# A change to a kernel

A Trainium2 kernel in raw Bass. Each change is traced through the code before it is run; then its result is given, and at the end why.

## The inputs

From the reference program:

~~~python
kernel_name = 'mk_seq_postln_d1_jaxref_r8_73e5c8'
~~~

The reference program's inputs, by name, type and shape:

~~~text
L0_attn_x: float32 [2, 1024, 256]
L0_attn_w_dkv: float32 [256, 64]
L0_attn_w_kr: float32 [256, 64]
L0_attn_w_uk: float32 [64, 2048]
L0_attn_w_uv: float32 [64, 2048]
L0_attn_w_dq: float32 [256, 192]
L0_attn_w_qr: float32 [192, 1024]
L0_attn_w_uq: float32 [192, 2048]
L0_attn_w_o: float32 [2048, 256]
L0_ffn_w1: float32 [682, 256]
L0_ffn_w3: float32 [682, 256]
L0_ffn_w2: float32 [256, 682]
~~~

## The kernel

This version passes the check below. Parts that the changes do not touch are left out, as marked.

~~~python
import math
from contextlib import ExitStack
import numpy as np
import concourse.bass as bass
from concourse import mybir
B, S, D = 2, 1024, 256
H, DR, DN, DV = 16, 64, 128, 128
KVR, QR = 64, 192
HID = 682
THETA = 10000.0
EPS = 1e-5
P = 128
QT = S // P
KT = S // P
KC = D // P
PAIRS = H // 2
HALF = S // 2
GROUPS = 4
HT = -(-HID // P)
# ... lines 20 to 23 left out
TILES = 4 * 4
EXP0, PT0, LO0, PV0, OUT0, ROW0, Y0, STORED0, READ0 = 2, 4, 2, 1, 1, 1, 2, 1, 1
# ... lines 26 to 31 left out
def build(nc, x, w_dkv, w_kr, w_uk, w_uv, w_dq, w_qr, w_uq, w_o, w1, w3, w2, cos, sin, out):
    F = mybir.dt.float32
    R = mybir.dt.float32r
    F16 = mybir.dt.float16
    I32 = mybir.dt.int32
    ALU = mybir.AluOpType
    ACT = mybir.ActivationFunctionType
    AX = mybir.AxisListType
    SCALE = 1.0 / math.sqrt(DR + DN)
    x_v = x.rearrange("b (t p) d -> b p t d", p=P)
# ... lines 42 to 47 stand in the diff
            return ctx.enter_context(nc.semaphore(name))
        def sb(stack, name, shape, dt):
            return stack.enter_context(nc.sbuf_tensor(name, shape, dt))
        base = -(-nc.sbuf_base // 64) * 64
        arena = sb(ctx, "arena", [P, (nc.sbuf_usable_end - base) // 4 - 32], F)
        top = [0]
        def lay(start, *tensors):
            made, at = [], start
            for name, shape, dt in tensors:
                made.append(nc.alloc_sbuf_tensor_at(name, shape, dt, offset=base + at))
# ... lines 58 to 69 stand in the diff
            ("minus_half", [P, 4], F),
            ("nmax", [P, 4], F), ("den", [P, 2, 2, 4], F), ("rden", [P, 2, 2, 4], F),
# ... lines 72 to 83 stand in the diff
        (PT_hi, PT_lo), _ = lay(SHARED_AT, ("PT_hi", [P, 2, 2, KT, HALF], F16), ("PT_lo", [P, 2, 2, KT, HALF], F16))
        (xq, xT, tcos, tsin, wkr, wkv, wdq, wdq_b), WORK_AT = lay(
            SHARED_AT, ("xq", [P, QT, D], F), ("xT", [P, KC, S], F), ("tcos", [P, S], F), ("tsin", [P, S], F),
            ("wkr", [P, KC, DR], F), ("wkv", [P, KC, P], F), ("wdq", [P, KC, P], F),
            ("wdq_b", [P, KC, 2, QR - P], F))
        (cq_hi, cq_lo, cq_s), MUL_AT = lay(
            WORK_AT, ("cq_hi", [P, S], R), ("cq_lo", [P, S], R),
            ("cq_s", [P, S], R))
# ... lines 92 to 105 stand in the diff
        (ones, asum), AT = lay(AT, ("ones", [P, P], F), ("asum", [P, 4], F))
        assert AT <= HEAD_AT
        (tern,), AT = lay(HEAD_AT, ("tern", [P, W], R))
        (below,), AT = lay(AT, ("below", [P, HT * D], F))
        assert AT <= SHARED_AT
        (w13, w2n, wT, AT_sb), _ = lay(
            WORK_AT, ("w13", [P, 2, HT, D], F), ("w2n", [P, KC, HT * P], F), ("wT", [P, 2, QR + 2 * KVR], F),
            ("AT", [P, 2, 2, P], F))
        ff = (w13[:, 0, :, :].rearrange("p t d -> p (t d)"), w13[:, 1, :, :].rearrange("p t d -> p (t d)"),
              w2n[:, :, :].rearrange("p t h -> p (t h)"))
        assert top[0] <= 4 * arena.shape[1], (top[0], 4 * arena.shape[1])
        Sa = ctx.enter_context(nc.psum_tensor("Sa", [P, S], F))
        Sb = ctx.enter_context(nc.psum_tensor("Sb", [P, S], F))
        Ta = ctx.enter_context(nc.psum_tensor("Ta", [P, HALF], F))
        Tb = ctx.enter_context(nc.psum_tensor("Tb", [P, HALF], F))
        Oa = ctx.enter_context(nc.psum_tensor("Oa", [P, HALF], F))
        Ob = ctx.enter_context(nc.psum_tensor("Ob", [P, HALF], F))
        SS, TS, OS = (Sa, Sb), (Ta, Tb), (Oa, Ob)
        SQ = (Sa[:, 0:HALF], Sa[:, HALF:S], Sb[:, 0:HALF], Sb[:, HALF:S])
        Y_BANKS = (SQ[2], SQ[3], SQ[2], SQ[3], SQ[2], SQ[3], Ta[:, :], Tb[:, :])
        FF = (SQ[2], SQ[3], Ta[:, :], Tb[:, :])
        held = sem("held")
        const_ready = sem("const_ready")
        w_qk_in = (sem("w_qk_in0"), sem("w_qk_in1"))
        w_o_in = (sem("w_o_in0"), sem("w_o_in1"), sem("w_o_in2"))
# ... lines 131 to 137 stand in the diff
        ff_tern, ff_ps, ff_sb, ff_out = sem("ff_tern"), sem("ff_ps"), sem("ff_sb"), sem("ff_out")
        proj_in = sem("proj_in")
        w_small = sem("w_small")
        xT_ps, xT_sb = sem("xT_ps"), sem("xT_sb")
        kv_ps, cqa_ps, cqb_ps = sem("kv_ps"), sem("cqa_ps"), sem("cqb_ps")
        k_lat, k_step, k_hi = sem("k_lat"), sem("k_step"), sem("k_hi")
        v_ps, v_hi = sem("v_ps"), sem("v_hi")
        cq_hid, cq_lod = sem("cq_hid"), sem("cq_lod")
        q_ps, rope_mul, rope_sum, lat_out = sem("q_ps"), sem("rope_mul"), sem("rope_sum"), sem("lat_out")
        turned_out = (sem("even_out"), sem("odd_out"))
        q_split_hi, q_split_lo = sem("q_split_hi"), sem("q_split_lo")
        scores_ready, max_ready, exp_done = sem("scores_ready"), sem("max_ready"), sem("exp_done")
# ... lines 150 to 156 stand in the diff
        h_ps, silu_done, gate_done = sem("h_ps"), sem("silu_done"), sem("gate_done")
        ghi_done, glo_done, y_ps, y_res = sem("ghi_done"), sem("glo_done"), sem("y_ps"), sem("y_res")
        y_ready, y_out, y_stored = sem("y_ready"), sem("y_out"), sem("y_stored")
        y_read = sem("y_read")
        block = ctx.enter_context(nc.Block())
        def hold(eng, s, value):
            eng.wait_ge(s, value)
            eng.sem_inc(held, 1)
        @block.sync
        def _(sp):
            def absorbed_weights(part, heads):
                cols = slice(heads[0] * DN, heads[1] * DN)
                sp.dma_start(wuq_a[:, cols], w_uq[0:P, cols]).then_inc(w_qk_in[part], 16)
                sp.dma_start(wuq_b[:, cols], w_uq[P:QR, cols]).then_inc(w_qk_in[part], 16)
                sp.dma_start(wuk[:, cols], w_uk[:, cols]).then_inc(w_qk_in[part], 16)
                sp.dma_start(wuv[:, cols], w_uv[:, cols]).then_inc(w_qk_in[part], 16)
            def output_weights(part, heads):
                sp.dma_start(wo[:, heads[0]:heads[1], :], wo_v[:, heads[0]:heads[1], :]).then_inc(w_o_in[part], 16)
# ... lines 175 to 179 left out
            sp.wait_ge(pad_ready, 3)
            for i, w in enumerate((w1, w3)):
                sp.dma_start(w13[:, i, 0:HT - 1, :],
                             w[0:(HT - 1) * P, :].rearrange("(t p) d -> p t d", p=P)).then_inc(w_ff_in, 16)
                sp.dma_start(w13[0:LAST, i, HT - 1, :], w[(HT - 1) * P:HID, :]).then_inc(w_ff_in, 16)
            sp.dma_start(w2n[:, :, 0:HID], w2.rearrange("(t p) h -> p t h", p=P)).then_inc(w_ff_in, 16)
            sp.dma_start(wqr[:, 0, :], w_qr[0:P, :]).then_inc(w_qr_in, 16)
            sp.dma_start(wqr[0:64, 1, :], w_qr[P:QR, :]).then_inc(w_qr_in, 16)
            sp.dma_start(wqr[64:128, 1, :], w_qr[P:QR, :]).then_inc(w_qr_in, 16)
            with sp.Fori(0, B) as b:
                sp.wait_ge(pv_done, b * 2 * PAIRS + PV0)
                sp.dma_start(xq[:, :, :], x_v[b]).then_inc(proj_in, 16)
                for kc in range(KC):
                    rows = slice(kc * P, (kc + 1) * P)
                    sp.dma_start(wkr[:, kc, :], w_kr[rows, :]).then_inc(proj_in, 16)
                    sp.dma_start(wkv[:, kc, DR:P], w_dkv[rows, :]).then_inc(proj_in, 16)
                    sp.dma_start(wdq[:, kc, :], w_dq[rows, 0:P]).then_inc(proj_in, 16)
                    for a in range(2):
                        sp.dma_start(wdq_b[:, kc, a, :], w_dq[rows, P:QR]).then_inc(proj_in, 16)
# ... lines 199 to 206 stand in the diff
                        sp.wait_ge(rope_sum, b * 2 * GROUPS + 2 * g + j + 1)
# ... lines 208 to 216 stand in the diff
        @block.gpsimd
        def _(pool):
            nc.gpsimd.memset(ident[:, :], 0.0).then_inc(const_ready, 1)
            nc.gpsimd.memset(ones[:, :], 1.0).then_inc(const_ready, 1)
            nc.gpsimd.memset(minus_half[:, :], -0.5).then_inc(const_ready, 1)
            pool.wait_ge(const_ready, 3)
            nc.gpsimd.affine_select(out=ident[:, :], in_=ident[:, :], compare_op=ALU.not_equal, fill=1.0, base=0,
                                    pattern=[[-1, P]], channel_multiplier=1).then_inc(const_ready, 1)
            for i in range(2):
                nc.gpsimd.memset(w13[:, i, HT - 1, :], 0.0).then_inc(pad_ready, 1)
            nc.gpsimd.memset(w2n[:, :, HID:HT * P], 0.0).then_inc(pad_ready, 1)
            pool.sem_inc(y_stored, STORED0)
            with pool.Fori(0, B) as b:
                def split_low(tile, pair, a):
                    pool.wait_ge(q_split_hi, pair * 2 + a + 1)
                    nc.gpsimd.tensor_tensor(Q_lo[:, a, :], QO[:, tile, :], Q_hi[:, a, :].bitcast(F),
                                            ALU.subtract).then_inc(q_split_lo, 1)
                for g in range(GROUPS):
                    for j, op in enumerate((ALU.subtract, ALU.add)):
# ... lines 236 to 238 left out
                        nc.gpsimd.tensor_tensor(turned[:, j, :], qmul[:, 2 * j, :], qmul[:, 2 * j + 1, :],
                                                op).then_inc(rope_sum, 1)
                    if g == 1:
                        for a in range(2):
                            split_low(a, b * PAIRS, a)
                def widen(group, h):
                    hold(pool, rden_ready, group + 1)
# ... lines 246 to 256 stand in the diff
                pair_pool(0, True, False)
                with pool.Fori(1, PAIRS - 1) as p:
# ... lines 259 to 264 stand in the diff
                                            ALU.pow).then_inc(ln_pow, 1)
                for h in range(2):
                    power(h, b * 4 + h + 1)
                def low_part(h, t):
                    pool.wait_ge(ghi_done, b * 2 * HT + HT * h + t + 1)
                    nc.gpsimd.tensor_tensor(g_lo[:, t, :], gate[:, t % 2, :], g_hi[:, t, :].bitcast(F),
# ... lines 271 to 277 stand in the diff
                low_part(1, 1)
                power(0, b * 4 + 3)
                for t in range(2, HT):
                    low_part(1, t)
                    if t == 3:
                        store(0)
                power(1, b * 4 + 4)
                store(1)
                pool.wait_ge(y_out, b * 32 + 32)
                pool.sem_inc(y_stored, 1)
        @block.scalar
        def _(act_):
            def copy(o, i, scale=1.0):
                return nc.scalar.activation(o, i, ACT.Copy, scale=scale)
            act_.sem_inc(exp_done, EXP0)
            act_.sem_inc(row_ready, ROW0)
            def weights_out(h):
                act_.wait_ge(wt_ps, h + 1)
                if h >= 2:
                    act_.wait_ge(prod_ps, h - 1)
                copy(wT[:, h % 2, :], TS[h % 2][:, 0:QR + 2 * KVR]).then_inc(wt_sb, 1)
            def products_out(j):
                act_.wait_ge(prod_ps, 2 * j + 2)
                if j >= 2:
                    act_.wait_ge(back_ps, j - 1)
                bank = OS[j % 2]
                copy(AT_sb[:, j % 2, 0, :], bank[:, 0:P])
                copy(AT_sb[:, j % 2, 1, :].rearrange("p (c r) -> p c r", c=2),
                     bank[:, P:QR].unsqueeze(1).broadcast_to([P, 2, QR - P])).then_inc(at_sb, 1)
            def product_high(j):
                act_.wait_ge(back_ps, j + 1)
                tile = 4 * (j // 2) + 2 + j % 2
                copy(Wq_hi[:, tile, :, :], SQ[j % 2][:, 0:256].rearrange("p (c m) -> p c m", c=2)).then_inc(prod_hi, 1)
# ... lines 311 to 316 left out
            def rotary_high(j, c):
                act_.wait_ge(w_qr_in, 48)
                src = wqr[:, c, :].rearrange("p (g m two) -> p two g m", two=2, m=P)[:, j]
                copy(Wq_hi[:, j::4, c, :], src).then_inc(qr_hi, 1)
            weights_out(0)
            weights_out(1)
            for h in range(H):
# ... lines 324 to 327 left out
                if h in (9, 10):
                    absolute_sum(h - 8)
                if h >= 12:
                    rotary_high((h - 12) // 2, h % 2)
                if h + 2 < H:
                    weights_out(h + 2)
            product_high(PAIRS - 1)
# ... lines 335 to 340 stand in the diff
                act_.wait_ge(proj_in, b * 208 + 208)
                copy(wkv[:, :, 0:DR].rearrange("p c (two i) -> p c two i", two=2),
                     wkr[:, :, :].rearrange("p c (i two) -> p c two i", two=2)).then_inc(w_small, 1)
                for n in range(4):
                    act_.wait_ge(xT_ps, b * 4 + n + 1)
                    copy(xT[:, n % 2, n // 2 * HALF:(n // 2 + 1) * HALF], (Oa[:, :], Ob[:, :], SQ[0], SQ[1])[n]).then_inc(xT_sb, 1)
# ... lines 347 to 358 stand in the diff
                def split_high(tile, pair, a, free):
                    if free is not None:
# ... lines 361 to 368 stand in the diff
                        act_.wait_ge(q_ps, b * 4 * GROUPS + 4 * g + 3 + i)
                        for n in range(2):
                            for a in range(2):
                                bank = (TS, OS)[i][n]
                                copy(QO[64:128, 4 * g + 2 * i + a, n * HALF:(n + 1) * HALF],
                                     bank[64 * a:64 * a + 64, :]).then_inc(lat_out, 1)
                    if g == 1:
# ... lines 376 to 379 left out
                        for a in range(2):
                            split_high(a, b * PAIRS, a, None)
                def exponent(tile, n):
                    act_.wait_ge(max_ready, tile + 1)
                    act_.wait_ge(pt_ps, tile * 2 + 2)
                    nc.scalar.activation(probs[:, n % 2, :], SS[n % 2][:, :], ACT.Exp, bias=nmax[:, n % 4:n % 4 + 1],
                                         accum_out=den[:, n // 8 % 2, n // 4 % 2, n % 4:n % 4 + 1]).then_inc(exp_done, 1)
# ... lines 387 to 391 left out
                def row_out(group):
                    act_.wait_ge(row_ps, group + 1)
                    act_.wait_ge(out_ready, group + 1)
                    copy(rden_row[:, :], Ob[:, :]).then_inc(row_ready, 1)
                def pair_act(p, first, last):
                    pair = b * PAIRS + p
# ... lines 398 to 420 left out
                def silu(h, t):
# ... lines 422 to 426 left out
                    nc.scalar.activation(act[:, t % 2, :], bank, ACT.Silu, scale=ffs[:, 0:1]).then_inc(silu_done, 1)
                def gate_high(h, t):
                    act_.wait_ge(gate_done, b * 2 * HT + HT * h + t + 1)
                    if h == 1 and t == 0:
                        act_.wait_ge(y_ps, b * 8 + 4)
                    copy(g_hi[:, t, :], gate[:, t % 2, :]).then_inc(ghi_done, 1)
# ... lines 433 to 442 left out
                for t in range(2, HT):
                    silu(1, t)
                    gate_high(1, t)
        @block.vector
        def _(dve):
            dve.sem_inc(pt_lo, LO0)
            dve.sem_inc(out_ready, OUT0)
            dve.sem_inc(y_ready, Y0)
# ... lines 451 to 461 stand in the diff
                dve.wait_ge(ff_step, 1)
                nc.vector.tensor_scalar(ffs[:, 3:6], ffs[:, 0:3], 0.5, None, ALU.mult).then_inc(ff_step, 1)
                nc.vector.tensor_tensor(ffs[:, 6:7], ffs[:, 1:2], ffs[:, 2:3], ALU.mult).then_inc(ff_step, 1)
                dve.wait_ge(ff_step, 3)
            def ternary_weight(i):
                if i:
                    dve.wait_ge(ff_tern, i)
                nc.vector.tensor_scalar(below[:, :], ff[i], -1.0, ffs[:, 3 + i:4 + i], ALU.mult, ALU.is_gt).then_inc(ff_step, 1)
                dve.wait_ge(ff_step, 4 + i)
                nc.vector.scalar_tensor_tensor(ff[i], ff[i], ffs[:, 3 + i:4 + i], below[:, :], ALU.is_gt,
                                               ALU.subtract).then_inc(ff_tern, 1)
            for j in range(PAIRS):
                product_low(j)
                if j == 3:
                    dve.wait_ge(w_ff_in, 80)
                    dve.wait_ge(pad_ready, 3)
                    nc.vector.tensor_reduce(asum[:, 0:1], ff[0], AX.X, ALU.add,
# ... lines 479 to 482 left out
                    ternary_weight(j - 5)
            for j in range(2):
                for c in range(2):
                    dve.wait_ge(qr_hi, 2 * j + c + 1)
                    src = wqr[:, c, :].rearrange("p (g m two) -> p two g m", two=2, m=P)[:, j]
                    nc.vector.tensor_tensor(Wq_lo[:, j::4, c, :], src, Wq_hi[:, j::4, c, :].bitcast(F),
# ... lines 489 to 494 stand in the diff
                nc.vector.tensor_tensor(kmul[0:32, 1, :], Sa[32:64, :], tsin[32:64, :], ALU.mult).then_inc(k_step, 1)
                dve.wait_ge(k_step, K0 + 2)
                nc.vector.tensor_tensor(Kf[0:32, :], kmul[0:32, 0, :], kmul[0:32, 1, :], ALU.subtract).then_inc(k_step, 1)
                nc.vector.tensor_tensor(Kf[32:64, :], kmul[32:64, 0, :], kmul[32:64, 1, :], ALU.add).then_inc(k_step, 1)
                dve.wait_ge(cq_hid, b * 3 + 1)
                nc.vector.scalar_tensor_tensor(cq_lo[:, :], Sb[:, :], SCALE, cq_hi[:, :].bitcast(F), ALU.mult,
                                               ALU.subtract).then_inc(cq_lod, 1)
                dve.wait_ge(cq_hid, b * 3 + 3)
                for n in range(2):
                    low = cq_s[64:128, n * HALF:(n + 1) * HALF]
                    nc.vector.scalar_tensor_tensor(low, TS[n][64:128, :], SCALE, low.bitcast(F), ALU.mult,
                                                   ALU.subtract).then_inc(cq_lod, 1)
# ... lines 507 to 510 left out
                nc.vector.tensor_scalar(vscale[64:128, 1:2], vscale[64:128, 0:1], 1e-30, None, ALU.max).then_inc(k_step, 1)
# ... lines 512 to 515 left out
                nc.vector.reciprocal(vscale[64:128, 2:3], vscale[64:128, 0:1]).then_inc(k_step, 1)
                nc.vector.tensor_scalar(vscale[64:128, 3:4], vscale[64:128, 0:1], 1.0 / (PROB_UP * VAL_UP), None,
                                        ALU.mult).then_inc(k_step, 1)
                dve.wait_ge(k_step, K0 + 9)
                nc.vector.tensor_copy(vscale[0:64, 3:4], vscale[64:128, 3:4])
                nc.vector.tensor_scalar(kmul[64:128, 0, :], Kf[64:128, :], vscale[64:128, 2:3], VAL_UP, ALU.mult,
                                        ALU.mult).then_inc(k_step, 1)
                dve.wait_ge(k_hi, b + 1)
                nc.vector.tensor_tensor(K_lo[:, :], Kf[:, :], K_hi[:, :].bitcast(F), ALU.subtract).then_inc(k_step, 1)
                dve.wait_ge(v_hi, b + 1)
                nc.vector.tensor_tensor(V_lo[:, :, :], Oa[:, :].rearrange("p (k c) -> p k c", k=KT), V_hi[:, :, :],
                                        ALU.subtract).then_inc(cq_lod, 1)
                dve.wait_ge(k_step, K0 + 11)
                for g in range(GROUPS):
                    for j, (tile, table, dst) in enumerate(((0, tcos, 0), (0, tsin, 2), (1, tsin, 1), (1, tcos, 3))):
# ... lines 531 to 534 left out
                        nc.vector.tensor_tensor(qmul[:, dst, :], SS[tile][:, :], table[:, :], ALU.mult).then_inc(rope_mul, 1)
                def maximum(tile, n):
                    dve.wait_ge(scores_ready, tile + 1)
                    nc.vector.tensor_reduce(nmax[:, n % 4:n % 4 + 1], SS[n % 2][:, :], AX.X, ALU.max,
                                            negate=True).then_inc(max_ready, 1)
                def transposed_low(tile, n):
                    for j in range(2):
                        dve.wait_ge(pt_hi, tile * 2 + j + 1)
                        place = (slice(None), 1 - n // 8, n // 4 % 2, slice(4 * j, 4 * j + 4), slice(n % 4 * P, n % 4 * P + P))
                        nc.vector.scalar_tensor_tensor(PT_lo[place], TS[j][:, :].rearrange("p (k q) -> p k q", k=4),
                                                       PROB_UP, PT_hi[place], ALU.mult, ALU.subtract).then_inc(pt_lo, 1)
                def reciprocal(group, h):
                    dve.wait_ge(exp_done, EXP0 + group * 8 + 8)
                    nc.vector.reciprocal(rden[:, h], den[:, h]).then_inc(rden_ready, 1)
# ... lines 549 to 555 stand in the diff
                    t0 = pair * TILES
                    for n in range(TILES):
                        h = n // 8
                        if n % 8 == 0:
                            if not first:
                                normalise(pair * 2 + h - 2, p * 2 - 2, h)
                            if not (first and h == 0):
                                reciprocal(pair * 2 + h - 1, 1 - h)
                        if not (last and n >= TILES - 2):
                            maximum(t0 + n + 2, n + 2)
                        transposed_low(t0 + n, n)
                for n in range(2):
                    maximum(b * PAIRS * TILES + n, n)
# ... lines 569 to 572 left out
                pair_dve(PAIRS - 1, False, True)
                group = b * PAIRS * 2 + 2 * PAIRS
                normalise(group - 2, 2 * PAIRS - 2, 0)
                reciprocal(group - 1, 1)
                def statistics(t, n):
                    nc.vector.bn_stats(stats[:, t, :], tok(res, t)).then_inc(att_res, 1)
                    hold(dve, att_res, n + 2)
                    nc.vector.bn_aggr(mv[:, t, :], stats[:, t, :]).then_inc(att_res, 1)
                def add_eps(h, n):
                    dve.wait_ge(att_res, n)
                    nc.vector.tensor_scalar(ve[:, 4 * h:4 * h + 4], mv[:, 4 * h:4 * h + 4, 1], EPS, None,
                                            ALU.add).then_inc(ln_step, 1)
                A0 = b * 48
# ... lines 586 to 592 stand in the diff
                def first_norm(h):
                    dve.wait_ge(ln_pow, b * 4 + h + 1)
# ... lines 595 to 601 stand in the diff
                def x1_low(h):
                    for c in range(KC):
                        dve.wait_ge(x1T_hid, b * 4 + 2 * h + c + 1)
                        nc.vector.tensor_tensor(x1T_lo[h][:, c, :], TS[c][:, :], x1T_hi[h][:, c, :].bitcast(F),
                                                ALU.subtract).then_inc(x1T_lod, 1)
                def gate_tile(h, t):
                    u = b * 2 * HT + HT * h + t
                    dve.wait_ge(silu_done, u + 1)
                    if HT * h + t >= 2:
                        dve.wait_ge(glo_done, u - 1)
                    bank = (Ob[:, :], Sa[:, HALF:S])[t % 2]
                    nc.vector.tensor_tensor(gate[:, t % 2, :], bank, act[:, t % 2, :], ALU.mult).then_inc(gate_done, 1)
                def result_rows(h):
                    for t in range(4 * h, 4 * h + 4):
                        n = A0 + 24 + 3 * t
                        dve.wait_ge(y_ps, b * 8 + t + 1)
                        nc.vector.scalar_tensor_tensor(tok(res, t), Y_BANKS[t][:, 0:D], ffs[:, 6:7],
                                                       tok(x1, t), ALU.mult, ALU.add).then_inc(att_res, 1)
                        dve.wait_ge(att_res, n + 1)
                        statistics(t, n)
                    add_eps(h, A0 + 24 + 12 * h + 12)
                def second_norm(h):
                    dve.wait_ge(ln_pow, b * 4 + 3 + h)
                    for t in range(4 * h, 4 * h + 4):
                        last = nc.vector.tensor_scalar(tok(yo, t), tok(res, t), mv[:, t, 0:1], rstd[:, t:t + 1],
                                                       ALU.subtract, ALU.mult)
                    last.then_inc(y_ready, 1)
# ... lines 629 to 647 left out
        def _(pe):
            mm = nc.tensor.matmul
# ... lines 650 to 652 left out
            def turn_weights(h):
# ... lines 654 to 657 left out
                bank, cols = TS[h % 2], slice(h * DN, (h + 1) * DN)
# ... lines 659 to 679 left out
            def turn_ternary(n):
# ... lines 681 to 683 left out
                for k in range(4):
# ... lines 685 to 689 left out
                    last = nc.tensor.transpose(FF[n % 4][:, k * P:(k + 1) * P], src, ident[:, :])
# ... lines 691 to 707 left out
            with pe.Fori(0, B) as b:
                pe.wait_ge(proj_in, b * 208 + 208)
                for n in range(4):
                    for t in range(4):
                        last = nc.tensor.transpose((Oa[:, :], Ob[:, :], SQ[0], SQ[1])[n][:, t * P:(t + 1) * P],
# ... lines 713 to 715 left out
                def project(outs, lhs, signal):
                    for n in range(2):
                        if signal is kv_ps:
                            pe.wait_ge(xT_sb, b * 4 + n + 3)
                        for kc in range(KC):
                            last = mm(outs[n], lhs(kc), xT[:, kc, n * HALF:(n + 1) * HALF],
# ... lines 722 to 728 left out
                def turn_values():
                    hold(pe, k_step, b * 11 + 10)
                    for k in range(KT):
                        last = nc.tensor.transpose(Oa[:, k * KVR:(k + 1) * KVR], kmul[64:128, 0, k * P:(k + 1) * P],
# ... lines 733 to 736 left out
                for g in range(GROUPS):
                    for j in range(4):
# ... lines 739 to 752 left out
                        terms = ((Wq_hi[:, t, 0, :], cq_hi), (Wq_hi[:, t, 0, :], cq_lo), (Wq_lo[:, t, 0, :], cq_hi),
                                 (Wq_hi[:, t, 1, :], cq_s), (Wq_lo[:, t, 1, :], cq_s))
                        for k, (w, c) in enumerate(terms):
# ... lines 756 to 761 left out
                            for n in range(2):
                                last = mm(outs[n], w, c[:, n * HALF:(n + 1) * HALF], start=(k == 0), stop=(k == 4))
                        last.then_inc(q_ps, 1)
                def scores(tile, n, pair):
# ... lines 766 to 768 left out
                    pe.wait_ge(exp_done, tile + 1)
                    bank = SS[n % 2]
                    for k, (w, c) in enumerate(((Q_hi, K_hi), (Q_hi, K_lo), (Q_lo, K_hi))):
                        for m in range(2):
                            last = mm(bank[:, m * HALF:(m + 1) * HALF], w[:, a, q:q + P], c[:, m * HALF:(m + 1) * HALF],
                                      start=(k == 0), stop=(k == 2))
                    last.then_inc(scores_ready, 1)
                def transpose_probs(tile, n):
                    pe.wait_ge(exp_done, EXP0 + tile + 1)
                    for j in range(2):
                        pe.wait_ge(pt_lo, tile * 2 + j + 1)
                        for k in range(4):
                            last = nc.tensor.transpose(TS[j][:, k * P:(k + 1) * P],
                                                       probs[:, n % 2, (4 * j + k) * P:(4 * j + k + 1) * P], ident[:, :])
                        last.then_inc(pt_ps, 1)
                def values(group, h, k):
                    if k == 0:
                        pe.wait_ge(pt_lo, LO0 + group * 16 + 16)
                        pe.wait_ge(out_ready, group + 1)
                    for i, (v, pt) in enumerate(((V_hi, PT_hi), (V_lo, PT_hi), (V_hi, PT_lo))):
                        for a in range(2):
                            last = mm(Oa[64 * a:64 * a + 64, :], v[:, k, :], pt[:, 1 - h, a, k, :],
                                      start=(k == 0 and i == 0), stop=(k == KT - 1 and i == 2))
                    if k == KT - 1:
                        last.then_inc(pv_done, 1)
                def sums_to_rows(group):
                    pe.wait_ge(wide_ready, group + 1)
                    pe.wait_ge(row_ready, group + 1)
                    for t in range(4):
                        last = nc.tensor.transpose(Ob[:, t * P:(t + 1) * P], rden_wide[:, t], ident[:, :])
                    last.then_inc(row_ps, 1)
                def pair_pe(p, first, last):
                    pair = b * PAIRS + p
                    t0 = pair * TILES
                    for n in range(TILES):
                        if not (last and n >= TILES - 2):
                            scores(t0 + n + 2, (n + 2) % TILES, pair + (n + 2) // TILES)
                        transpose_probs(t0 + n, n)
                        if not (first and n < 8):
                            values(pair * 2 + n // 8 - 1, 1 - n // 8, n % 8)
                            if n % 8 == 2:
                                sums_to_rows(pair * 2 + n // 8 - 1)
                pe.wait_ge(k_step, b * 11 + 11)
                pe.wait_ge(rope_mul, b * 4 * GROUPS + 4 * GROUPS)
                for n in range(2):
                    scores(b * PAIRS * TILES + n, n, b * PAIRS)
                pe.wait_ge(lat_out, b * 8 * GROUPS + 8 * GROUPS)
                pair_pe(0, True, False)
                with pe.Fori(1, PAIRS - 1) as p:
# ... lines 818 to 836 stand in the diff
                        pe.wait_ge(x1T_lod, b * 4 + 2)
                    else:
                        pe.wait_ge(pt_lo, LO0 + b * 2 * TILES * PAIRS + 2 * TILES * PAIRS)
                    for c in range(KC):
                        for t in range(4):
                            last = nc.tensor.transpose(TS[c][:, t * P:(t + 1) * P],
                                                       tok(x1, 4 * h + t)[:, c * P:(c + 1) * P], ident[:, :])
                    last.then_inc(x1T_ps, 1)
                def hidden(h, t):
                    u = b * 2 * HT + HT * h + t
                    if HT * h + t >= 2:
                        pe.wait_ge(gate_done, u - 1)
                    elif t == 0:
                        pe.wait_ge(row_ready, ROW0 + b * 2 * PAIRS + 2 * PAIRS)
                    else:
                        pe.wait_ge(att_res, b * 48 + 3 * 5 + 1)
                    banks = ((Oa[:, :], Ob[:, :]), SQ[0:2])[t % 2]
                    for i in range(2):
                        for k in range(4):
                            w = TT[:, (i * 2 * HT + k // 2 * HT + t) * P:(i * 2 * HT + k // 2 * HT + t + 1) * P]
                            last = mm(banks[i], w, (x1T_hi, x1T_lo)[k % 2][h][:, k // 2, :], start=(k == 0), stop=(k == 3))
                    last.then_inc(h_ps, 1)
                def down(tiles, waits):
                    for i in range(HT):
                        if waits:
                            pe.wait_ge(glo_done, b * 2 * HT + HT * (tiles[0] // 4) + i + 1)
                        w = TT[:, 4 * HT * P + i * D:4 * HT * P + (i + 1) * D]
                        for u in tiles:
                            if i == 0 and u < 6:
                                pe.wait_ge(att_res, b * 48 + (24 if u < 2 else 24 + 3 * (u - 2) + 1))
                            for k in range(2):
                                last = mm(Y_BANKS[u][:, 0:D], (g_hi, g_lo)[k][:, i, u % 4 * P:u % 4 * P + P], w,
# ... lines 869 to 883 stand in the diff
                hidden(0, 1)
                turn_x1(1)
                for t in range(2, HT):
                    hidden(0, t)
                pe.wait_ge(x1T_lod, b * 4 + 4)
                hidden(1, 0)
# ... lines 890 to 892 left out
                for t in range(2, HT):
# ... lines 894 to 907 left out
        args.append(nc.dram_tensor(name, a.shape, mybir.dt.from_np(a.dtype), kind="ExternalInput").ap())
# ... lines 909 to 912 left out
~~~

## The check

Each version is built for the chip and then run in the instruction-level simulator with its race detector on. The run must end, and the outputs must be finite and agree with the reference within bounds. A version can fail by a data race, a semaphore race, a deadlock, NaN or inf, wrong values, a read of memory that it has not written, or a refusal by the build. The simulator fills memory that was never written with NaN and refuses most reads of bytes that still belong to an earlier tile.

## Change 1, to the kernel above

~~~diff
--- before.py
+++ after.py
@@ -42,6 +42,7 @@
     out_v = out.rearrange("b (t p) d -> b p t d", p=P)
     wo_v = w_o.rearrange("(h n) d -> n h d", n=DV)
     ternary = nc.dram_tensor("ternary", [P, W], F, kind="Internal").ap()
+    wvo_low = nc.dram_tensor("wvo_low", [P, PAIRS * D], F, kind="Internal").ap()
     ctx = ExitStack()
     with ctx:
         def sem(name):
@@ -58,12 +59,13 @@
                 at += -(-math.prod(shape[1:]) * (2 if dt == F16 else 4) // 64) * 64
             top[0] = max(top[0], at)
             return made, at
-        ((ident, Wq_hi, Wq_lo, Wvo, K_hi, K_lo, V_hi, V_lo, vscale, ffs, minus_half,
-          nmax, den, rden, rden_wide, rden_row, stats, mv, ve, rstd), QO_AT) = lay(
+        (ident, Wq_hi, Wq_lo, Wvo_hi), K_AT = lay(
             0, ("ident", [P, P], F),
             ("Wq_hi", [P, H, 2, P], R), ("Wq_lo", [P, H, 2, P], R),
-            ("Wvo", [P, PAIRS, D], F),
-            ("K_hi", [P, S], R), ("K_lo", [P, S], R),
+            ("Wvo_hi", [P, PAIRS, D], R))
+        (K_hi, K_lo, V_hi, V_lo, vscale, ffs, minus_half, nmax, den, rden, rden_wide, rden_row, stats, mv, ve,
+         rstd), QO_AT = lay(
+            K_AT, ("K_hi", [P, S], R), ("K_lo", [P, S], R),
             ("V_hi", [P, KT, KVR], F16), ("V_lo", [P, KT, KVR], F16),
             ("vscale", [P, 4], F),
             ("ffs", [P, 8], F),
@@ -72,12 +74,9 @@
             ("rden_wide", [P, 4, 2, KVR], F),
             ("rden_row", [P, HALF], F),
             ("stats", [P, QT, 6], F), ("mv", [P, QT, 2], F), ("ve", [P, QT], F), ("rstd", [P, QT], F))
+        (Wvo_lo,), _ = lay(K_AT, ("Wvo_lo", [P, PAIRS, D], R))
         (QO,), HEAD_AT = lay(QO_AT, ("QO", [P, H, S], F))
-        def rows_in(slot):
-            return QO[:, slot:slot + 3:2, :].rearrange("p s (t d) -> p s t d", d=D)
-        xr, res, x1, yo = rows_in(1), rows_in(5), rows_in(9), rows_in(13)
-        def tok(rows, t):
-            return rows[:, t // 4, t % 4, :]
+        (O_parts,), _ = lay(QO_AT, ("O_parts", [P, H, S], R))
         (Q_hi, Q_lo, probs), SHARED_AT = lay(
             HEAD_AT, ("Q_hi", [P, 2, S], R), ("Q_lo", [P, 2, S], R), ("probs", [P, 2, S], F))
         (TT,), _ = lay(HEAD_AT, ("TT", [P, W], R))
@@ -92,14 +91,26 @@
         (qmul,), _ = lay(MUL_AT, ("qmul", [P, 4, S], F))
         (Kf, kmul), _ = lay(MUL_AT, ("Kf", [P, S], F), ("kmul", [P, 2, S], F))
         (turned,), _ = lay(SHARED_AT, ("turned", [P, 2, S], F))
-        (x1T_hi0, x1T_lo0, g_hi, g_lo), _ = lay(
-            WORK_AT, ("x1T_hi0", [P, KC, HALF], R), ("x1T_lo0", [P, KC, HALF], R),
-            ("g_hi", [P, HT, HALF], R), ("g_lo", [P, HT, HALF], R))
+        PT_BYTES = KT * S * 2
+        (res1,), AT = lay(WORK_AT, ("res1", [P, 4, D], F))
+        assert AT <= SHARED_AT + 2 * PT_BYTES
+        (xr, res0, x1a), _ = lay(
+            SHARED_AT + 3 * PT_BYTES, ("xr", [P, QT, D], F), ("res0", [P, 4, D], F), ("x1a", [P, 4, D], F))
+        (x1b, x1T_hi0, x1T_lo0), AT = lay(
+            SHARED_AT + 2 * PT_BYTES, ("x1b", [P, 4, D], F), ("x1T_hi0", [P, KC, HALF], R),
+            ("x1T_lo0", [P, KC, HALF], R))
+        assert AT <= SHARED_AT + 3 * PT_BYTES
+        def tok(halves, t):
+            return halves[t // 4][:, t % 4, :]
+        xr_h, res, x1 = (xr[:, 0:4, :], xr[:, 4:8, :]), (res0, res1), (x1a, x1b)
+        act = QO[:, 0, :].rearrange("p (t q) -> p t q", t=2)
+        gate = QO[:, 2, :].rearrange("p (t q) -> p t q", t=2)
         (x1T_hi1,), _ = lay(QO_AT + 4 * S, ("x1T_hi1", [P, KC, HALF], R))
         (x1T_lo1,), _ = lay(QO_AT + 3 * 4 * S, ("x1T_lo1", [P, KC, HALF], R))
+        (g_hi, g_lo), AT = lay(QO_AT + 4 * 4 * S, ("g_hi", [P, HT, HALF], R), ("g_lo", [P, HT, HALF], R))
+        assert AT <= QO_AT + 14 * 4 * S
+        yo = tuple(QO[:, 14 + h, :].rearrange("p (t d) -> p t d", d=D) for h in range(2))
         x1T_hi, x1T_lo = (x1T_hi0, x1T_hi1), (x1T_lo0, x1T_lo1)
-        act = QO[:, 0, :].rearrange("p (t q) -> p t q", t=2)
-        gate = QO[:, 2, :].rearrange("p (t q) -> p t q", t=2)
         (wuq_a, wuq_b, wuk, wuv, wo, wqr), AT = lay(
             QO_AT, ("wuq_a", [P, H * DN], F), ("wuq_b", [QR - P, H * DN], F), ("wuk", [KVR, H * DN], F),
             ("wuv", [KVR, H * DV], F), ("wo", [P, H, D], F), ("wqr", [P, 2, H * DR], F))
@@ -131,7 +142,8 @@
         w_qr_in, w_ff_in = sem("w_qr_in"), sem("w_ff_in")
         pad_ready = sem("pad_ready")
         wt_ps, wt_sb = sem("wt_ps"), sem("wt_sb")
-        prod_ps, at_sb, wvo_sb, back_ps = sem("prod_ps"), sem("at_sb"), sem("wvo_sb"), sem("back_ps")
+        prod_ps, at_sb, back_ps = sem("prod_ps"), sem("at_sb"), sem("back_ps")
+        wvo_hid, wvo_sb, wvo_out = sem("wvo_hid"), sem("wvo_sb"), sem("wvo_out")
         prod_hi, prod_lo = sem("prod_hi"), sem("prod_lo")
         qr_hi, qr_lo = sem("qr_hi"), sem("qr_lo")
         ff_sum, abs_done, ff_mean, ff_step = sem("ff_sum"), sem("abs_done"), sem("ff_mean"), sem("ff_step")
@@ -150,7 +162,8 @@
         pt_ps, pt_hi, pt_lo = sem("pt_ps"), sem("pt_hi"), sem("pt_lo")
         pv_done, rden_ready, row_ps, row_ready = sem("pv_done"), sem("rden_ready"), sem("row_ps"), sem("row_ready")
         wide_ready = sem("wide_ready")
-        out_ready = sem("out_ready")
+        out_ready, out_hi, out_lo = sem("out_ready"), sem("out_hi"), sem("out_lo")
+        wvo_in = sem("wvo_in")
         xr_in, tt_in = sem("xr_in"), sem("tt_in")
         att_ps, att_res, ln_step, ln_pow = sem("att_ps"), sem("att_res"), sem("ln_step"), sem("ln_pow")
         x1_ready, x1T_ps, x1T_hid, x1T_lod = sem("x1_ready"), sem("x1T_ps"), sem("x1T_hid"), sem("x1T_lod")
@@ -199,8 +212,6 @@
                 sp.dma_start(tcos[:, :], cos).then_inc(proj_in, 16)
                 sp.dma_start(tsin[:, :], sin).then_inc(proj_in, 16)
                 for g in range(GROUPS):
-                    if g == 1:
-                        hold(sp, y_ready, b * 2 + Y0)
                     if g == 3:
                         hold(sp, y_stored, b + STORED0)
                     for j in range(2):
@@ -208,9 +219,11 @@
                         for s in range(4):
                             sp.dma_start(QO[32 * j:32 * j + 32, 4 * g + s, :],
                                          turned[32 * s:32 * s + 32, j, :]).then_inc(turned_out[j], 16)
-                sp.wait_ge(q_split_lo, b * H + 4)
-                for h in range(2):
-                    sp.dma_start(xr[:, h, :, :], x_v[b][:, 4 * h:4 * h + 4, :]).then_inc(xr_in, 16)
+                hold(sp, scores_ready, b * TILES * PAIRS + TILES * PAIRS)
+                sp.wait_ge(wvo_out, 16)
+                sp.dma_start(Wvo_lo[:, :, :].rearrange("p j d -> p (j d)").bitcast(F), wvo_low).then_inc(wvo_in, 16)
+                sp.wait_ge(pv_done, b * 2 * PAIRS + PV0 + 2 * PAIRS - 1)
+                sp.dma_start(xr[:, :, :], x_v[b]).then_inc(xr_in, 16)
                 sp.wait_ge(ff_out, 16)
                 sp.wait_ge(pt_ps, b * 2 * TILES * PAIRS + 2 * TILES * PAIRS + PT0)
                 sp.dma_start(TT[:, :].bitcast(F), ternary).then_inc(tt_in, 16)
@@ -246,11 +259,22 @@
                     src = rden[:, h].rearrange("p a t -> p t a").unsqueeze(3).broadcast_to([P, 4, 2, KVR])
                     nc.gpsimd.tensor_scalar(rden_wide[:, :, :, :], src, 1.0, 1.0, ALU.mult,
                                             ALU.mult).then_inc(wide_ready, 1)
+                def split_out(group, pair_row, h):
+                    cols = slice(h * HALF, (h + 1) * HALF)
+                    hold(pool, out_ready, OUT0 + group + 1)
+                    nc.gpsimd.tensor_scalar(O_parts[:, pair_row, cols], QO[:, pair_row + 1, cols], 1.0, 1.0, ALU.mult,
+                                            ALU.mult).then_inc(out_hi, 1)
+                    pool.wait_ge(out_hi, group + 1)
+                    nc.gpsimd.tensor_tensor(O_parts[:, pair_row + 1, cols], QO[:, pair_row + 1, cols],
+                                            O_parts[:, pair_row, cols].bitcast(F), ALU.subtract).then_inc(out_lo, 1)
                 def pair_pool(p, first, last):
                     pair = b * PAIRS + p
                     if not first:
                         widen(pair * 2 - 1, 1)
+                        split_out(pair * 2 - 2, p * 2 - 2, 0)
                     widen(pair * 2, 0)
+                    if not first:
+                        split_out(pair * 2 - 1, p * 2 - 2, 1)
                     if not last:
                         for a in range(2):
                             split_low(p * 2 + 2 + a, pair + 1, a)
@@ -259,6 +283,8 @@
                     pair_pool(p, False, False)
                 pair_pool(PAIRS - 1, False, True)
                 widen(b * PAIRS * 2 + 2 * PAIRS - 1, 1)
+                for h in range(2):
+                    split_out(b * PAIRS * 2 + 2 * PAIRS - 2 + h, 2 * PAIRS - 2, h)
                 def power(h, n):
                     pool.wait_ge(ln_step, n)
                     nc.gpsimd.tensor_tensor(rstd[:, 4 * h:4 * h + 4], ve[:, 4 * h:4 * h + 4], minus_half[:, :],
@@ -271,7 +297,7 @@
                                             ALU.subtract).then_inc(glo_done, 1)
                 def store(h):
                     pool.wait_ge(y_ready, b * 2 + h + 1 + Y0)
-                    nc.gpsimd.dma_start(out_v[b][:, 4 * h:4 * h + 4, :], yo[:, h, :, :]).then_inc(y_out, 16)
+                    nc.gpsimd.dma_start(out_v[b][:, 4 * h:4 * h + 4, :], yo[h]).then_inc(y_out, 16)
                 for t in range(HT):
                     low_part(0, t)
                 low_part(1, 0)
@@ -335,6 +361,8 @@
             for n in range(9):
                 act_.wait_ge(ff_ps, n + 1)
                 copy(tern[:, n * HALF:(n + 1) * HALF], FF[n % 4]).then_inc(ff_sb, 1)
+            act_.wait_ge(wvo_sb, PAIRS)
+            act_.dma_start(wvo_low, Wvo_lo[:, :, :].rearrange("p j d -> p (j d)").bitcast(F)).then_inc(wvo_out, 16)
             act_.wait_ge(ff_sb, 9)
             act_.dma_start(ternary, tern[:, :].bitcast(F)).then_inc(ff_out, 16)
             with act_.Fori(0, B) as b:
@@ -347,12 +375,14 @@
                 act_.wait_ge(kv_ps, b + 1)
                 copy(Kf[64:128, :], Sa[64:128, :]).then_inc(k_lat, 1)
                 act_.wait_ge(cqa_ps, b + 1)
+                act_.wait_ge(y_ready, b * 2 + Y0)
                 copy(cq_hi[:, :], Sb[:, :], SCALE).then_inc(cq_hid, 1)
                 act_.wait_ge(cqb_ps, b + 1)
                 for n in range(2):
                     copy(cq_s[:, n * HALF:(n + 1) * HALF], TS[n][:, :], SCALE).then_inc(cq_hid, 1)
                 act_.wait_ge(k_lat, b + 1)
                 act_.wait_ge(k_step, b * 11 + 4)
+                act_.wait_ge(wvo_out, 16)
                 copy(K_hi[:, :], Kf[:, :]).then_inc(k_hi, 1)
                 act_.wait_ge(v_ps, b + 1)
                 copy(V_hi[:, :, :], Oa[:, :].rearrange("p (k c) -> p k c", k=KT)).then_inc(v_hi, 1)
@@ -361,8 +391,6 @@
                         act_.wait_ge(scores_ready, free)
                     copy(Q_hi[:, a, :], QO[:, tile, :]).then_inc(q_split_hi, 1)
                 for g in range(GROUPS):
-                    if g == 1:
-                        act_.wait_ge(y_ready, b * 2 + Y0)
                     if g == 3:
                         act_.wait_ge(y_stored, b + STORED0)
                     for i in range(2):
@@ -451,11 +479,14 @@
             dve.sem_inc(y_read, READ0)
             def product_low(j):
                 dve.wait_ge(at_sb, j + 1)
-                nc.vector.tensor_copy(Wvo[:, j, :], OS[j % 2][:, 256:512]).then_inc(wvo_sb, 1)
+                nc.vector.tensor_copy(Wvo_hi[:, j, :], OS[j % 2][:, 256:512]).then_inc(wvo_hid, 1)
                 dve.wait_ge(prod_hi, j + 1)
                 tile = 4 * (j // 2) + 2 + j % 2
                 nc.vector.tensor_tensor(Wq_lo[:, tile, :, :], SQ[j % 2][:, 0:256].rearrange("p (c m) -> p c m", c=2),
                                         Wq_hi[:, tile, :, :].bitcast(F), ALU.subtract).then_inc(prod_lo, 1)
+                dve.wait_ge(wvo_hid, j + 1)
+                nc.vector.tensor_tensor(Wvo_lo[:, j, :], OS[j % 2][:, 256:512], Wvo_hi[:, j, :].bitcast(F),
+                                        ALU.subtract).then_inc(wvo_sb, 1)
             def ternary_scales():
                 dve.wait_ge(ff_mean, 1)
                 nc.vector.tensor_scalar(ffs[:, 0:3], Sb[:, 0:3], 1.0 / (HID * D), None, ALU.mult).then_inc(ff_step, 1)
@@ -489,6 +520,7 @@
                                             ALU.subtract).then_inc(qr_lo, 1)
             with dve.Fori(0, B) as b:
                 K0 = b * 11
+                dve.wait_ge(y_ready, b * 2 + Y0)
                 dve.wait_ge(kv_ps, b + 1)
                 nc.vector.tensor_tensor(kmul[0:64, 0, :], Sa[0:64, :], tcos[0:64, :], ALU.mult)
                 nc.vector.tensor_tensor(kmul[32:64, 1, :], Sa[0:32, :], tsin[0:32, :], ALU.mult).then_inc(k_step, 1)
@@ -549,7 +581,7 @@
                 def normalise(group, pair_row, h):
                     dve.wait_ge(pv_done, PV0 + group + 1)
                     dve.wait_ge(row_ready, ROW0 + group + 1)
-                    nc.vector.scalar_tensor_tensor(QO[:, pair_row, h * HALF:(h + 1) * HALF], Oa[:, :], vscale[:, 3:4],
+                    nc.vector.scalar_tensor_tensor(QO[:, pair_row + 1, h * HALF:(h + 1) * HALF], Oa[:, :], vscale[:, 3:4],
                                                    rden_row[:, :], ALU.mult, ALU.mult).then_inc(out_ready, 1)
                 def pair_dve(p, first, last):
                     pair = b * PAIRS + p
@@ -586,7 +618,7 @@
                 def attention_rows(h):
                     for t in range(4 * h, 4 * h + 4):
                         dve.wait_ge(att_ps, b * 8 + t + 1)
-                        nc.vector.tensor_tensor(tok(res, t), SQ[t % 4][:, 0:D], tok(xr, t), ALU.add).then_inc(att_res, 1)
+                        nc.vector.tensor_tensor(tok(res, t), SQ[t % 4][:, 0:D], tok(xr_h, t), ALU.add).then_inc(att_res, 1)
                         dve.wait_ge(att_res, A0 + 3 * t + 1)
                         statistics(t, A0 + 3 * t)
                     add_eps(h, A0 + 12 * h + 12)
@@ -595,7 +627,7 @@
                     for t in range(4 * h, 4 * h + 4):
                         nc.vector.tensor_scalar(tok(x1, t), tok(res, t), mv[:, t, 0:1], rstd[:, t:t + 1],
                                                 ALU.subtract, ALU.mult).then_inc(x1_ready, 1)
-                dve.wait_ge(xr_in, b * 32 + 32)
+                dve.wait_ge(xr_in, b * 16 + 16)
                 attention_rows(0)
                 first_norm(0)
                 normalise(group - 1, 2 * PAIRS - 2, 1)
@@ -818,19 +850,26 @@
                     pair_pe(p, False, False)
                 pair_pe(PAIRS - 1, False, True)
                 group = b * PAIRS * 2 + 2 * PAIRS - 1
-                def project_out(t):
-                    if t < 4:
-                        pe.wait_ge(exp_done, EXP0 + b * TILES * PAIRS + TILES * PAIRS)
-                    else:
-                        pe.wait_ge(att_res, b * 48 + 3 * (t - 4) + 1)
-                    for j in range(PAIRS):
-                        if t in (0, 4) and j == PAIRS - 2:
-                            pe.wait_ge(out_ready, OUT0 + b * 2 * PAIRS + 2 * PAIRS - 2 + t // 4)
-                        if t in (0, 4) and j == PAIRS - 1:
-                            pe.wait_ge(out_ready, OUT0 + b * 2 * PAIRS + 2 * PAIRS - 1 + t // 4)
-                        last = mm(SQ[t % 4][:, 0:D], QO[:, 2 * j, t * P:(t + 1) * P], Wvo[:, j, :],
-                                  start=(j == 0), stop=(j == PAIRS - 1))
-                    last.then_inc(att_ps, 1)
+                def project_out(tiles):
+                    h = tiles[0] // 4
+                    for js in (range(PAIRS - 1), (PAIRS - 1,)):
+                        pe.wait_ge(out_lo, b * 2 * PAIRS + (2 * PAIRS - 2 if js[0] == 0 else 2 * PAIRS - 1 + h))
+                        for t in tiles:
+                            if js[0] == 0:
+                                if t < 4:
+                                    pe.wait_ge(exp_done, EXP0 + b * TILES * PAIRS + TILES * PAIRS)
+                                else:
+                                    pe.wait_ge(att_res, b * 48 + 3 * (t - 4) + 1)
+                            terms = [(O_parts[:, 2 * j + lo, t * P:(t + 1) * P], Wvo_hi[:, j, :])
+                                     for j in js for lo in range(2)]
+                            terms += [(O_parts[:, 2 * j, t * P:(t + 1) * P], Wvo_lo[:, j, :]) for j in js]
+                            for k, (o, w) in enumerate(terms):
+                                if t == 0 and k == 2 * (PAIRS - 1):
+                                    pe.wait_ge(wvo_in, b * 16 + 16)
+                                last = mm(SQ[t % 4][:, 0:D], o, w, start=(js[0] == 0 and k == 0),
+                                          stop=(js[0] > 0 and k == len(terms) - 1))
+                            if js[0] > 0:
+                                last.then_inc(att_ps, 1)
                 def turn_x1(h):
                     pe.wait_ge(x1_ready, b * 8 + 4 * h + 4)
                     if h:
@@ -869,15 +908,14 @@
                                           start=(i == 0 and k == 0), stop=(i == HT - 1 and k == 1))
                             if i == HT - 1:
                                 last.then_inc(y_ps, 1)
-                project_out(0)
+                project_out((0, 1))
                 sums_to_rows(group)
-                for t in range(1, 4):
-                    project_out(t)
+                project_out((2, 3))
                 for k in range(KT):
                     values(group, 1, k)
                 turn_x1(0)
-                for t in range(4, QT):
-                    project_out(t)
+                project_out((4, 5))
+                project_out((6, 7))
                 pe.wait_ge(tt_in, b * 16 + 16)
                 pe.wait_ge(x1T_lod, b * 4 + 2)
                 hidden(0, 0)
~~~

### Trace

1. The hunks, in the diff's order.
   - A DRAM tensor `wvo_low` [128, 2048] is added.
   - `Wvo` becomes `Wvo_hi` (R), `Wvo_lo` is laid at `K_AT` over `K_hi`/`K_lo`, and `O_parts` (R) is laid over `QO`.
   - `xr`, `res0`, `res1`, `x1a`, `x1b`, `x1T_*0` move into the PT area; `g_hi`, `g_lo`, `yo` move into `QO`.
   - New semaphores: `wvo_hid`, `wvo_out`, `out_hi`, `out_lo`, `wvo_in`.
   - SP loses the g == 1 hold on `y_ready`, loads `Wvo_lo`, and loads `xr` in one DMA.
   - Pool gains `split_out`, in `pair_pool` and after the last `widen`; `store` uses `yo[h]`.
   - ACT stores `Wvo_lo` and waits on `y_ready` before `cq_hi` and on `wvo_out` before `K_hi`.
   - DVE splits the Wvo product, waits on `y_ready` per batch, writes `normalise` to `pair_row + 1`, and waits for `xr_in` at 16.
   - PE's `project_out` takes a pair of tiles and three terms.

2. Is the `Wvo_lo` overlay sized and ordered? `Wvo_lo` is 8·256·4 = 8192 bytes; `K_hi` plus `K_lo` are 4096 + 4096, so it ends where `V_hi` starts. DVE writes it during setup, ACT stores it after `wvo_sb` reaches 8, and `copy(K_hi...)` waits for `wvo_out` 16. `K_lo` follows through `k_hi`. SP reloads it after `scores_ready` reaches 128b + 128, when all reads of K are over. PE waits for `wvo_in` 16b + 16 before the first `Wvo_lo` term (t = 0, k = 14). In batch 1, `K_hi` waits for `k_step` 15, which DVE reaches only after its `att_ps` waits of batch 0. The overlay holds.

3. Does the PT area hold the new tiles? `PT_BYTES` is 16384; PT_hi slots sit at 0 and 16384, PT_lo slots at 32768 and 49152. `WORK_AT` is at 28160, so `res1` is 28160..32256, below 32768. `x1b`, `x1T_hi0`, `x1T_lo0` fill 32768..45056, and `xr`, `res0`, `x1a` fill 49152..65536. The last h = 1 group reads slot 0. SP loads `xr` after `pv_done` reaches 16b + 16, which is PV0 = 1 plus 15 groups, so slot 1 is finished by then. `x1b` and `x1T` in slot 0 come after the last `values`. This closes.

4. Can batch 1 overwrite the tail of batch 0? `cq_hi` lies over `res1`; ACT waits for `y_ready` 4, that is Y0 = 2 plus two `second_norm` calls. The input DMAs end at 28160, short of `res1`. In `QO`, `g_hi` takes slots 4..6 and `g_lo` 7..9; PE reads them in `down` before any `q_ps` of batch 1, and the writers of `QO` follow `q_ps`. The Trainium skill's TensorE page states that matmuls complete in program order. `yo` in slots 14 and 15 is covered by the g == 3 holds on `y_stored`. No overlap is left open here.

5. Is the Wvo split sound? `tensor_copy` to `Wvo_hi` increments `wvo_hid`, and the subtract waits for j + 1 and then increments `wvo_sb`. The signal now follows the second read of `OS[j % 2]`. The reuse waits on PE are in left-out lines; nothing printed contradicts them.

6. Are `split_out`'s operands good? The group writes `QO[:, pair_row + 1, cols]`; Pool copies it to row `pair_row` of `O_parts` as R, waits on `out_hi`, then subtracts in place. All operands are in SBUF, as Pool requires. Those rows held Q tiles of a pair whose splits were finished before its scores. `out_lo` counts one per group in order, and PE waits for 16b + 14, then 15 or 16. That matches the groups needed by tiles 0..3 and 4..7.

7. Does the extra work in the Pool stream keep every wait reachable? For a middle pair, p = 3, b = 0: `widen(5, 1)` waits for `rden_ready` 6, preceded on DVE by `normalise(4, ...)`; then `split_out(4, 4, 0)` waits for `out_ready` 6 = OUT0 + 5, already given. `widen(6, 0)` waits for `rden_ready` 7, after `normalise(5, ...)`, which gives `out_ready` 7 for `split_out(5, 4, 1)`. Each trip proceeds. At p = 0 there is no `split_out`.

8. The end of batch 0 needs the same treatment. `pair_dve` for p = 1..7 performs 14 normalisations, so `out_ready` is 1 + 14 = 15. Then `group = 16`, `normalise(group - 2, ...)` makes it 16, and `reciprocal(15, 1)` gives `rden_ready` 16. Pool passes `widen(15, 1)`, and `split_out(14, 14, 0)` waits for 16 and passes. The next trip is `split_out(15, 14, 1)`, whose line `hold(pool, out_ready, OUT0 + group + 1)` waits for 17.

9. Who makes `out_ready` 17? Only `normalise(group - 1, 2 * PAIRS - 2, 1)`, group 15. On DVE the order is `attention_rows(0)`, `first_norm(0)`, then that `normalise`. PE can feed `attention_rows(0)`: `project_out((0, 1))` and `((2, 3))` need `out_lo` 15, which `split_out(14...)` gives, so `att_ps` reaches 4. DVE then issues `add_eps(0, ...)` and enters `first_norm(0)`, which begins with `dve.wait_ge(ln_pow, b * 4 + h + 1)`, that is 1.

10. Who makes `ln_pow` 1? The printed increment is in `power`, on Pool. `for h in range(2): power(h, b * 4 + h + 1)` stands after the new loop `for h in range(2): split_out(...)`. Pool is therefore held at `out_ready` 17 before it can issue `power(0, 1)`. DVE is held at `ln_pow` 1 before it can issue the `normalise` that brings 17.

11. Is there another source for either count? `out_ready` starts at OUT0 = 1 from one `sem_inc` and otherwise rises only in `normalise`, at most 16 by this point. `ln_pow` starts with no printed increment. Each queue issues in program order, so neither engine passes its wait. Before the change Pool went from `widen(15, 1)` straight to `power`, and no such cycle stood there. PE also stops in `project_out((4, 5))` at `out_lo` 16.

12. The cycle is met in batch 0 on every schedule, before any output is stored. The earlier steps found no race, unwritten read or illegal operand ahead of it. The forecast is a deadlock between Pool's second tail `split_out` and DVE's `first_norm(0)`.

Verdict before the run: it deadlocks (chance of passing: 3 in 100).

### Result

The version deadlocked.

~~~text
DeadlockException: Deadlock detected!
simulate(): machine quiescent with 11 timeline(s) still parked — deadlock:
  Core 0: DVE waits for PL, PL waits for DVE.
  The program has branches, so an instruction said to be still to come may never run.
  Core 0: DVE is stuck at I-2910 (TensorScalarPtr, kernel.py:628): ln_pow (Sem172) is 0 and must be >= 1. PL I-489 (TensorTensor, kernel.py:290) would add 1, but comes 4 instructions after I-482, where PL is stuck; 3 more instructions would add to it.
  Core 0: PL is stuck at I-482 (EventSemaphore, just before kernel.py:265): out_ready (Sem163) is 16 and must be >= 17. DVE I-2325 (TensorScalarPtr, kernel.py:584) adds 1 on each pass of its loop, and DVE is stuck in that loop at I-2910; 5 more instructions would add to it.
  Core 0: ACT is stuck at I-1750 (Activation, kernel.py:317): x1T_ps (Sem174) is 0 and must be >= 1. PE I-5504 (Matmult, kernel.py:881) would add 1, but comes 8 instructions after I-6140, where PE is stuck; 
~~~

## Trying a fix

Steps 8 to 11 found this fault: DVE's `ln_pow` 0 against 1 is `first_norm(0)`, PL's `out_ready` 16 against 17 the second tail `split_out`. A repair must place `power(0, ...)` between the two tail splits; the remaining stall lines follow, and the message is cut.

~~~diff
--- before.py
+++ after.py
@@ -284,6 +284,4 @@
                 pair_pool(PAIRS - 1, False, True)
                 widen(b * PAIRS * 2 + 2 * PAIRS - 1, 1)
-                for h in range(2):
-                    split_out(b * PAIRS * 2 + 2 * PAIRS - 2 + h, 2 * PAIRS - 2, h)
                 def power(h, n):
                     pool.wait_ge(ln_step, n)
@@ -291,4 +289,5 @@
                                             ALU.pow).then_inc(ln_pow, 1)
                 for h in range(2):
+                    split_out(b * PAIRS * 2 + 2 * PAIRS - 2 + h, 2 * PAIRS - 2, h)
                     power(h, b * 4 + h + 1)
                 def low_part(h, t):
~~~

Pool now gives `out_lo` 15, then `ln_pow` 1, so DVE can reach the `normalise` that brings `out_ready` 17. The second split gives `out_lo` 16 for tiles 4 to 7 before `power(1, ...)` waits for `ln_step` 2. No count or space changes. The remaining risk is a later race or overlay conflict in the tail or batch 1, which the deadlock would have hidden; the printed waits appear to cover these. Chance of passing: 80 in 100.

The patched version passed the check.

The run confirms that the reordered tail ends and passes; the patched version was not run on a chip. It cures the fault: all four splits and powers stay, and no overlap is lost, since count 17 follows `ln_pow` 1 anyway. "A repair must place `power(0, ...)`" is too strong: moving the last `normalise` ahead of `first_norm(0)` would also break the cycle (not run).

## Why change 1 failed

The rule that decides comes from the code: two in-order queues may not each wait for a count that the other raises only behind its own wait. The Trainium skill's PSUM page adds that VectorE and GpSimdE queues are strict FIFO. Before the change PE, not Pool, waited for the last two `out_ready` counts, in `project_out`, so Pool was free to run `power`. A chip would hang too (not run); the Trainium skill's page on hangs names unsatisfiable semaphore waits as a usual cause.

The trace in hindsight. The forecast was right; steps 8 to 10 decided it, and they hold.

Step 1 is false in part: `yo` was already in `QO` (slots 13 and 15) and `x1T_*0` already lay in the PT area from `WORK_AT` on, so these only change place there. Nothing in the forecast hangs on it.

Step 11 is false in "PE also stops in `project_out((4, 5))` at `out_lo` 16". `turn_x1(0)` comes first, and `pe.wait_ge(x1_ready, b * 8 + 4 * h + 4)` needs 4 from `first_norm(0)`, which is stuck, so PE stops there. The message agrees: the transpose that raises `x1T_ps` comes 8 instructions after the place where PE is stuck.

Step 5 rests partly on left-out PE lines. The first run settles the cycle; the overlay claims of steps 2 to 4 stand on the code and, as far as left-out lines go, on the pass of the patched version.

To carry over. When a blocking step is added to an engine's queue ahead of an older signal, check whether the producer of the awaited count itself waits, earlier in its own queue, for that signal, directly or through other queues, most of all in the tail after a loop where the order differs.
